# A change to a kernel

A Trainium2 kernel in Tile for eight cores. Each change is traced through the code before it is run; then its result is given, and at the end why.

## The inputs

From the reference program:

~~~python
kernel_name = 'mk_adaln_d1_jaxref_r8_ba6dca'
~~~

The reference program's inputs, by name, type and shape, before any split over the cores:

~~~text
L0_attn_x: bfloat16 [4, 512, 256]
L0_attn_W_in: bfloat16 [256, 256]
L0_attn_W_gate: bfloat16 [1024, 256]
L0_attn_b_gate: bfloat16 [1024]
L0_attn_rms_w: bfloat16 [64]
L0_attn_W_out: bfloat16 [256, 256]
L0_ffn_gate_w: bfloat16 [16, 256]
L0_ffn_w1: bfloat16 [16, 352, 256]
L0_ffn_w2: bfloat16 [16, 256, 176]
L0_ffn_shared_w1: bfloat16 [704, 256]
L0_ffn_shared_w2: bfloat16 [256, 352]
L0_c: bfloat16 [4, 256]
L0_wmod: bfloat16 [256, 1536]
~~~

## The kernel

This version passes the check below.

~~~python
import concourse.bass as bass
from concourse import mybir
from concourse.libnrt import PhysicalAddress
from concourse.replica_groups import get_dma_mask_from_physical
BF = mybir.dt.bfloat16
F32 = mybir.dt.float32
ACT = mybir.ActivationFunctionType
OP = mybir.AluOpType
ENG = mybir.EngineType
B_AXES = ("core_a", "core_b")
def input_shard_spec():
    return {
        "L0_attn_x": (B_AXES, None, None),
        "L0_c": (B_AXES, None),
    }
def kernel(tc, ins, outs):
    nc = tc.nc
    with (
        tc.tile_pool(name="sb", bufs=1) as sb,
        tc.tile_pool(name="wk", bufs=4) as wk,
        tc.tile_pool(name="dr", bufs=1, space=bass.MemoryType.DRAM) as dr,
        tc.tile_pool(name="ps", bufs=6, space=bass.MemoryType.PSUM) as ps,
        tc.tile_pool(name="acc", bufs=1, space=bass.MemoryType.PSUM) as accp,
    ):
        with tc.manual_schedule(engines={ENG.PE, ENG.Activation, ENG.DVE, ENG.Pool, ENG.SP}):
            body(tc, nc, ins, outs, sb, wk, dr, ps, accp)
def body(tc, nc, ins, outs, sb, wk, dr, ps, accp):
    V, S, G, T = nc.vector, nc.scalar, nc.gpsimd, nc.tensor
    x = ins["L0_attn_x"]
    w1 = ins["L0_ffn_w1"]
    w2 = ins["L0_ffn_w2"]
    wmod = ins["L0_wmod"]
    out = outs[0].rearrange("b s f -> (b s) f")
    def bank(name, dt=F32):
        return ps.tile([128, 512 if dt == F32 else 1024], dt, name=name, tag="b")
    zer = sb.tile([128, 512], BF, name="zer")
    V.memset(zer[:], 0.0)
    rows = sb.tile([8, 128], BF, name="rows")
    rmr = sb.tile([1, 128], BF, name="rmr")
    eps6 = sb.tile([128, 1], F32, name="eps6")
    V.memset(eps6[:], 1e-6)
    mhalf = sb.tile([128, 4], F32, name="mhalf")
    V.memset(mhalf[:], -0.5)
    hsel = sb.tile([128, 2], BF, name="hsel")
    V.memset(hsel[:], 0.0)
    V.memset(hsel[0:64, 0:1], 1.0 / 64)
    V.memset(hsel[64:128, 1:2], 1.0 / 64)
    half_v = V.partition_id() % 2
    own_v = bass.ds(half_v * 256, 256)
    own_vt = [bass.ds(half_v * 256 + t * 128, 128) for t in range(2)]
    own_t = nc.tensor.partition_id() % 2
    ident = sb.tile([128, 128], BF, name="ident")
    G.memset(ident[:], 1.0)
    G.affine_select(ident[:], ident[:], pattern=[[-1, 128]], compare_op=OP.is_equal, fill=0.0, base=0, channel_multiplier=1)
    py = [accp.tile([128, 512], F32, name=f"py{t}") for t in range(2)]
    idle = [py[1]]
    def warm(n):
        for _ in range(n):
            T.matmul(idle[0][:, 0:256], zer[:, 0:128], zer[:, 0:256], start=True, stop=True)
    xt = sb.tile([128, 4, 256], BF, name="xt")
    xf = x.rearrange("b s f -> (b s) f")
    nc.sync.dma_start(xt[:, 0:2, :], xf[0:256, :].rearrange("(t p) f -> p t f", p=128))
    S.dma_start(xt[:, 2:4, :], xf[256:512, :].rearrange("(t p) f -> p t f", p=128))
    crow = sb.tile([2, 128], BF, name="crow")
    G.dma_start(crow[:], ins["L0_c"].rearrange("b (k p) -> (b k) p", p=128))
    win = sb.tile([128, 2, 256], BF, name="win")
    wm = sb.tile([128, 2, 1536], BF, name="wm")
    wmr = wmod.rearrange("(k p) n -> p k n", p=128)
    S.dma_start(win[:], ins["L0_attn_W_in"].rearrange("(k p) n -> p k n", p=128))
    S.dma_start(wm[:, :, 0:512], wmr[:, :, 0:512])
    b4 = ins["L0_attn_b_gate"].rearrange("(hf h2 t d) -> hf t h2 d", hf=2, h2=2, t=4)
    for hf in range(2):
        G.dma_start(rows[hf * 4:hf * 4 + 4, :].rearrange("t (h d) -> t h d", h=2), b4[hf])
    G.dma_start(rmr[:].rearrange("o (h d) -> o h d", h=2),
                ins["L0_attn_rms_w"].rearrange("(o d) -> o d", o=1).unsqueeze(1).to_broadcast([1, 2, 64]))
    wgT = sb.tile([128, 2, 1024], BF, name="wgT")
    for hf in range(2):
        nc.sync.dma_start_transpose(wgT[:, :, hf * 512:(hf + 1) * 512], ins["L0_attn_W_gate"][hf * 512:(hf + 1) * 512, :])
    gwT = sb.tile([128, 2, 16], BF, name="gwT")
    won = sb.tile([128, 2, 256], BF, name="won")
    nc.sync.dma_start(wm[:, :, 512:1536], wmr[:, :, 512:1536])
    nc.sync.dma_start(won[:], ins["L0_attn_W_out"].rearrange("(k p) n -> p k n", p=128))
    nc.sync.dma_start_transpose(gwT[:], ins["L0_ffn_gate_w"][:, :])
    sw1T = sb.tile([128, 2, 704], BF, name="sw1T")
    w2f = w2.rearrange("e h i -> (e h) i")
    sw2 = ins["L0_ffn_shared_w2"]
    w2T = sb.tile([128, 16, 256], BF, name="w2T")
    w2tn = sb.tile([128, 2, 16, 48], BF, name="w2tn")
    w2t = sb.tile([128, 6, 256], BF, name="w2t")
    sw2T = sb.tile([128, 3, 256], BF, name="sw2T")
    for k in range(2):
        nc.sync.dma_start(w2tn[:, k], w2.rearrange("e (k p) i -> p k e i", p=128)[:, k, :, 128:176])
    w1f = w1.rearrange("e o h -> (e o) h")
    w1T = [sb.tile([128, 2, 4, 352], BF, name=f"w1T{j}") for j in range(4)]
    for j in range(4):
        nc.sync.dma_start_transpose(
            w1T[j][:].rearrange("p k e o -> p k (e o)"), w1f[j * 1408:(j + 1) * 1408, :])
    nc.sync.dma_start_transpose(sw1T[:], ins["L0_ffn_shared_w1"][:, :])
    nc.sync.dma_start_transpose(sw2T[:, 2, :], sw2[:, 224:352])
    for j in range(2):
        nc.sync.dma_start_transpose(
            w2T[:, 8 * j:8 * j + 8, :].rearrange("p e h -> p (e h)"), w2f[j * 2048:(j + 1) * 2048, 0:128])
    nc.sync.dma_start_transpose(sw2T[:, 0:2, :], sw2[:, 0:256])
    st = sb.tile([128, 4, 6], F32, name="st")
    mv = sb.tile([128, 4, 2], F32, name="mv")
    ve1 = sb.tile([128, 4], F32, name="ve1")
    rs1 = sb.tile([128, 4], F32, name="rs1")
    wup = sb.tile([128, 1], F32, name="wup")
    S.activation(wup[:], eps6[:], ACT.Tanh)
    own_s = bass.ds((S.partition_id() % 2) * 256, 256)
    xm = sb.tile([128, 4, 256], BF, name="xm")
    dg1 = [sb.tile([128, 128], BF, name=f"dg1{t}") for t in range(4)]
    def stats1(tt):
        ts = (2 * tt, 2 * tt + 1)
        sl = slice(2 * tt, 2 * tt + 2)
        for t in ts:
            V.bn_stats(st[:, t, :], xt[:, t, :])
        for t in ts:
            V.bn_aggr(mv[:, t, :], st[:, t, :])
        V.tensor_scalar(ve1[:, sl], mv[:, sl, 1], 1e-5, None, op0=OP.add)
        G.tensor_tensor(rs1[:, sl], ve1[:, sl], mhalf[:, 0:2], op=OP.pow)
    def center_s(t):
        S.activation(xm[:, t, :], xt[:, t, :], ACT.Identity, bias=mv[:, t, 0:1], scale=-1.0)
    def diag1(tt):
        for t in (2 * tt, 2 * tt + 1):
            V.tensor_scalar(dg1[t][:], ident[:], rs1[:, t:t + 1], -1.0, op0=OP.mult, op1=OP.mult)
    warm(10)
    pcr = bank("pcr", BF)
    T.transpose(pcr[:, 0:2], crow[:], ident[0:2, 0:2])
    stats1(0)
    th = sb.tile([128, 2], F32, name="th")
    scl = sb.tile([128, 2], BF, name="scl")
    center_s(0)
    center_s(1)
    S.activation(th[:], pcr[:, 0:2], ACT.Tanh, scale=0.5)
    stats1(1)
    V.scalar_tensor_tensor(scl[:], th[:], 1.0, pcr[:, 0:2], op0=OP.add, op1=OP.mult)
    diag1(0)
    V.tensor_scalar(xm[:, 3, :], xt[:, 3, :], mv[:, 3, 0:1], -1.0, op0=OP.subtract, op1=OP.mult)
    center_s(2)
    wgi = [sb.tile([128, 2, 512], BF, name=f"wgi{i}") for i in range(2)]
    def fuse(hf, m, p):
        for k in range(2):
            T.matmul(p[:], win[:, k, m * 128:(m + 1) * 128],
                     wgT[:, k, hf * 512:(hf + 1) * 512].rearrange("p (h2 t d) -> p t h2 d", h2=2, t=4),
                     start=(k == 0), stop=(k == 1))
        return p
    md = sb.tile([128, 12], F32, name="md")
    hT = sb.tile([128, 2, 512], BF, name="hT")
    rms = sb.tile([128, 1], F32, name="rms")
    bg = sb.tile([128, 2, 4], F32, name="bg")
    bgh = sb.tile([128, 2, 4], F32, name="bgh")
    pt = [[bank("pt") for _ in range(2)] for _ in range(2)]
    def tr1(tt):
        for k in range(2):
            for t in range(2):
                q = 2 * tt + t
                T.matmul(pt[tt][k][:, t * 128:(t + 1) * 128], xm[:, q, k * 128:(k + 1) * 128], dg1[q][:], start=True, stop=True)
    def mod1_v(tt):
        V.tensor_scalar(hT[:, 0, tt * 256:tt * 256 + 256], pt[tt][0][:, 0:256], md[:, 2:3], md[:, 0:1], op0=OP.mult, op1=OP.add)
    def mod1_s(tt):
        S.activation(hT[:, 1, tt * 256:tt * 256 + 256], pt[tt][1][:, 0:256], ACT.Identity, bias=md[:, 1:2], scale=md[:, 3:4])
    f00 = fuse(0, 0, py[0])
    S.copy(wgi[0][:, 0, :], f00[:])
    pm = bank("pm")
    for j in range(4):
        for k in range(2):
            T.matmul(pm[:, j:j + 1], wm[:, k, j * 128:(j + 1) * 128], scl[:, k:k + 1], start=(k == 0), stop=(k == 1))
    V.tensor_scalar(md[:, 0:2], pm[:, 0:2], 0.5, None, op0=OP.mult)
    V.tensor_scalar(md[:, 2:4], pm[:, 2:4], 0.5, 1.0, op0=OP.mult, op1=OP.add)
    tr1(0)
    f01 = fuse(0, 1, bank("pwg"))
    diag1(1)
    mod1_s(0)
    S.copy(wgi[0][:, 1, 0:256], f01[:, 0:256])
    mod1_v(0)
    tr1(1)
    T.transpose(pm[:, 0:4].bitcast(BF), rows[:], ident[0:8, 0:8])
    f1 = [fuse(1, 0, py[1])]
    mod1_s(1)
    mod1_v(1)
    V.tensor_scalar(bgh[:].rearrange("p hf t -> p (hf t)"), pm[:, 0:4].bitcast(BF), 0.5, None, op0=OP.mult)
    V.tensor_copy(bg[:].rearrange("p hf t -> p (hf t)"), pm[:, 0:4].bitcast(BF))
    V.tensor_copy(wgi[0][:, 1, 256:512], f01[:, 256:512])
    def gate(hf, t, sl, n):
        pg = bank("pg")
        for k in range(2):
            T.matmul(pg[:, 0:n], wgi[hf][:, k, t * 128:(t + 1) * 128], hT[:, k, sl], start=(k == 0), stop=(k == 1))
        return pg
    ft = [sb.tile([128, 512], F32, name=f"ft{h}") for h in range(2)]
    it = [sb.tile([128, 512], BF, name=f"it{h}") for h in range(2)]
    ct = [sb.tile([128, 512], BF, name=f"ct{h}") for h in range(2)]
    ic = [sb.tile([128, 512], BF, name=f"ic{h}") for h in range(2)]
    cc = [sb.tile([128, 512], F32, name=f"cc{h}") for h in range(2)]
    ot = [sb.tile([128, 256], BF, name=f"ot{h}") for h in range(2)]
    full, lo, hi = slice(0, 512), slice(0, 256), slice(256, 512)
    def f_gate(hf, sl):
        n = sl.stop - sl.start
        pf = gate(hf, 1, sl, n)
        S.activation(ft[hf][:, sl], pf[:, 0:n], ACT.Tanh, bias=bgh[:, hf, 1:2], scale=0.5)
    def i_gate(hf):
        G.tensor_scalar(ft[hf][:], ft[hf][:], 0.5, 0.5, op0=OP.mult, op1=OP.add)
        pi = gate(hf, 0, full, 512)
        S.activation(it[hf][:], pi[:], ACT.Exp, bias=bg[:, hf, 0:1])
    def c_gate(hf, sl):
        n = sl.stop - sl.start
        pc = gate(hf, 3, sl, n)
        S.activation(ct[hf][:, sl], pc[:, 0:n], ACT.Tanh, bias=bg[:, hf, 3:4])
    def scan_in(hf, sl):
        V.tensor_tensor(ic[hf][:, sl], it[hf][:, sl], ct[hf][:, sl], op=OP.mult)
    def scan(hf, sl):
        V.tensor_tensor_scan(cc[hf][:, sl], ft[hf][:, sl], ic[hf][:, sl],
                             cc[hf][:, 255:256] if sl.start else 0.0, op0=OP.mult, op1=OP.add)
    f_gate(0, lo)
    f1.append(fuse(1, 1, bank("pwg")))
    f_gate(0, hi)
    i_gate(0)
    c_gate(0, full)
    for m in range(2):
        V.tensor_copy(wgi[1][:, m, :], f1[m][:])
    scan_in(0, full)
    scan(0, full)
    f_gate(1, full)
    i_gate(1)
    c_gate(1, full)
    scan_in(1, full)
    scan(1, full)
    pm2 = bank("pm2")
    for i, j in enumerate((4, 5, 10, 11, 6, 7, 8, 9)):
        for k in range(2):
            T.matmul(pm2[:, i:i + 1], wm[:, k, j * 128:(j + 1) * 128], scl[:, k:k + 1], start=(k == 0), stop=(k == 1))
    prm = bank("prm", BF)
    T.transpose(prm[:, 0:1], rmr[:], ident[0:1, 0:1])
    S.activation(md[:, 4:10], pm2[:, 0:6], ACT.Copy, scale=0.5)
    S.activation(md[:, 10:12], pm2[:, 6:8], ACT.Copy, scale=0.5, bias=1.0)
    gg = sb.tile([128, 6], F32, name="gg")
    sg = sb.tile([128, 4], F32, name="sg")
    G.tensor_scalar(sg[:], md[:, 4:8], 0.0, 0.5, op0=OP.is_ge, op1=OP.subtract)
    G.tensor_tensor(gg[:, 0:4], md[:, 4:8], sg[:], op=OP.mult)
    G.tensor_scalar(gg[:, 0:4], gg[:, 0:4], 0.125, 4.0, op0=OP.max, op1=OP.mult)
    G.tensor_tensor(gg[:, 0:4], gg[:, 0:4], sg[:], op=OP.mult)
    wos = sb.tile([128, 2, 256], BF, name="wos")
    woT = sb.tile([128, 2, 256], BF, name="woT")
    sq = [sb.tile([128, 256], BF, name=f"sq{h}") for h in range(2)]
    vv = [sb.tile([128, 4], F32, name=f"vv{h}") for h in range(2)]
    rsc = [sb.tile([128, 4], BF, name=f"rsc{h}") for h in range(2)]
    hh = sb.tile([128, 2, 256], BF, name="hh")
    pos = []
    def ogate(hf, po):
        S.activation(ot[hf][:], po[:, 0:256], ACT.Tanh, bias=bgh[:, hf, 2:3], scale=0.5)
    def meansq(hf):
        p = bank("pms")
        for t in range(2):
            T.matmul(p[:, t * 2:t * 2 + 2], sq[hf][:, t * 128:(t + 1) * 128], hsel[:], start=True, stop=True)
        return p
    def spread(hf, t, p):
        for h2 in range(2):
            T.matmul(p[h2 * 64:h2 * 64 + 64, 0:128],
                     rsc[hf][:, t * 2 + h2:t * 2 + h2 + 1].to_broadcast([128, 64]), ident[:], start=True, stop=True)
    cn = [[sb.tile([128, 128], F32, name=f"cn{h}{t}") for t in range(2)] for h in range(2)]
    tn = [[sb.tile([128, 128], BF, name=f"tn{h}{t}") for t in range(2)] for h in range(2)]
    def normed(hf, t, p):
        V.tensor_tensor(cn[hf][t][:], cc[hf][:, own_vt[t]], p[:, 0:128], op=OP.mult)
        S.activation(tn[hf][t][:], cn[hf][t][:], ACT.Tanh, scale=rms[:])
    def gated(hf, t):
        tl = slice(t * 128, (t + 1) * 128)
        V.tensor_tensor(hh[:, hf, tl], ot[hf][:, tl], tn[hf][t][:], op=OP.mult)
    S.activation(sq[0][:], cc[0][:, own_s], ACT.Square)
    po = [gate(hf, 2, bass.ds(own_t * 256, 256), 256) for hf in range(2)]
    ogate(0, po[0])
    ms0 = meansq(0)
    S.activation(vv[0][:], ms0[:, 0:4], ACT.Identity, bias=eps6[:])
    G.tensor_tensor(rsc[0][:], vv[0][:], mhalf[:], op=OP.pow)
    ogate(1, po[1])
    w2tv = w2tn[:].rearrange("p k e (q c) -> p k (e q) c", q=8)
    for c0, nch in ((0, 4), (4, 2)):
        p = bank("pw2", BF)
        for c in range(c0, c0 + nch):
            for k in range(2):
                o_ = (c - c0) * 256 + k * 128
                T.transpose(p[:, o_:o_ + 128], w2tv[:, k, :, c], ident[:])
        S.copy(w2t[:, c0:c0 + nch, :].rearrange("p c h -> p (c h)"), p[:, 0:256 * nch])
    V.tensor_tensor(sq[1][:], cc[1][:, own_v], cc[1][:, own_v], op=OP.mult)
    V.tensor_copy(rms[:], prm[:, 0:1])
    ms1 = meansq(1)
    pr = [bank("pr") for t in range(2)]
    for t in range(2):
        spread(0, t, pr[t])
    def w_out(d):
        V.tensor_scalar(wos[:, d, :], won[:, d, :], gg[:, d:d + 1], 0.5, op0=OP.mult, op1=OP.mult)
    w_out(0)
    V.tensor_scalar(vv[1][:], ms1[:, 0:4], 1e-6, None, op0=OP.add)
    for t in range(2):
        G.tensor_tensor(rsc[1][:, 2 * t:2 * t + 2], vv[1][:, 2 * t:2 * t + 2], mhalf[:, 0:2], op=OP.pow)
    w_out(1)
    V.reciprocal(gg[:, 4:6], gg[:, 2:4])
    pw = bank("pw", BF)
    for c in range(2):
        for d in range(2):
            T.transpose(pw[:, c * 256 + d * 128:c * 256 + (d + 1) * 128], wos[:, d, c * 128:(c + 1) * 128], ident[:])
    S.copy(woT[:].rearrange("p c d -> p (c d)"), pw[:, 0:512])
    for hf in range(2):
        V.tensor_scalar(ot[hf][:], ot[hf][:], 1.0, None, op0=OP.add)
    for t in range(2):
        normed(0, t, pr[t])
    px = py
    for t in range(2):
        T.matmul(px[t][:, 0:256], ident[:], xt[:, bass.ds(own_t * 2 + t, 1), :].squeeze(1), start=True, stop=False)
    for t in range(2):
        spread(1, t, pr[t])
    pt2 = [[bank("pt2") for _ in range(2)] for _ in range(2)]
    pl = bank("pl")
    idle[0] = pl
    warm(3)
    normed(1, 0, pr[0])
    normed(1, 1, pr[1])
    for hf in range(2):
        for t in range(2):
            gated(hf, t)
    grd = dr.tile([2, 2, 128], F32, name="grd")
    gbr = sb.tile([128, 2, 256], F32, name="gbr")
    G.dma_start(grd[:].rearrange("a k p -> p (a k)"), gg[:, 2:6])
    S.activation(wup[:], eps6[:], ACT.Silu)
    w1t = sb.tile([128, 2, 2, 16, 48], BF, name="w1t")
    def w1_tail(j):
        for k in range(2):
            G.tensor_copy(w1t[:, k, :, 4 * j:4 * j + 4, :],
                          w1T[j][:, k].rearrange("p e (u o) -> p u e o", u=2)[:, :, :, 128:176])
    w1_tail(0)
    w1_tail(1)
    x2 = sb.tile([128, 2, 256], F32, name="x2")
    h2T = sb.tile([128, 2, 256], BF, name="h2T")
    st2 = sb.tile([128, 2, 6], F32, name="st2")
    mv2 = sb.tile([128, 2, 2], F32, name="mv2")
    ve2 = sb.tile([128, 2], F32, name="ve2")
    rs2 = sb.tile([128, 2], F32, name="rs2")
    xn2 = sb.tile([128, 2, 256], BF, name="xn2")
    dg = [sb.tile([128, 128], BF, name=f"dg{t}") for t in range(2)]
    for t in range(2):
        for hf in range(2):
            T.matmul(px[t][:, 0:256], hh[:, hf, t * 128:(t + 1) * 128], woT[:, hf, :], start=False, stop=(hf == 1))
    def ve2_(t):
        V.tensor_scalar(ve2[:, t:t + 1], mv2[:, t, 1:2], 1e-5, None, op0=OP.add)
        G.tensor_tensor(rs2[:, t:t + 1], ve2[:, t:t + 1], mhalf[:, t:t + 1], op=OP.pow)
    def aggr2(t):
        V.bn_aggr(mv2[:, t, :], st2[:, t, :])
        S.activation(xn2[:, t, :], px[t][:, 0:256], ACT.Identity, bias=mv2[:, t, 0:1], scale=-1.0)
    V.bn_stats(st2[:, 0, :], px[0][:, 0:256])
    aggr2(0)
    V.bn_stats(st2[:, 1, :], px[1][:, 0:256])
    ve2_(0)
    aggr2(1)
    ve2_(1)
    G.dma_start(gbr[:].rearrange("p a h -> p (a h)"),
                grd[:].rearrange("a k p -> (a k p)").unsqueeze(0).to_broadcast([128, 512]))
    warm(9)
    for t in range(2):
        tl = slice(t * 128, (t + 1) * 128)
        V.tensor_scalar(dg[t][:], ident[:], rs2[:, t:t + 1], -1.0, op0=OP.mult, op1=OP.mult)
        if t:
            warm(1)
        for k in range(2):
            T.matmul(pt2[t][k][:, 0:128], xn2[:, t, k * 128:(k + 1) * 128], dg[t][:], start=True, stop=True)
    for t in range(2):
        tl = slice(t * 128, (t + 1) * 128)
        V.tensor_scalar(h2T[:, 0, tl], pt2[t][0][:, 0:128], md[:, 10:11], md[:, 8:9], op0=OP.mult, op1=OP.add)
        S.activation(h2T[:, 1, tl], pt2[t][1][:, 0:128], ACT.Identity, bias=md[:, 9:10], scale=md[:, 11:12])
    for t in range(2):
        S.copy(x2[:, t, :], px[t][:, 0:256])
    w1_tail(2)
    w1_tail(3)
    xg = sb.tile([128, 256], F32, name="xg")
    xh = sb.tile([128, 256], BF, name="xh")
    xl = sb.tile([128, 256], BF, name="xl")
    w1tv = w1t[:].rearrange("p k u e (q c) -> p k u (e q) c", q=8)
    G.memset(sw2T[0:32, 2, :], 0.0)
    units = ([("e", e) for e in range(6)] + [("t", c) for c in range(6)] + [("s", 0), ("s", 128)]
             + [("e", e) for e in range(6, 16)] + [("s", 224)])
    groups = [units[u:u + 2] for u in range(0, 25, 2)]
    u_of = {un: i for i, un in enumerate(units)}
    mm = sb.tile([128, 25, 256], BF, name="mm")
    CB = sb.tile([128, 16, 256], BF, name="CB")
    CBt = sb.tile([128, 256], BF, name="CBt")
    def lhs(kind, c, k, up):
        if kind == "s":
            return sw1T[:, k, up * 352 + c:up * 352 + c + 128]
        if kind == "e":
            return w1T[c // 4][:, k, c % 4, up * 176:up * 176 + 128]
        return w1tv[:, k, up, :, c]
    acts = {}
    def first(g, between=None):
        grp = groups[g]
        n = 256 * len(grp)
        pg, pu = bank("pg1"), bank("pu1")
        parts = (slice(0, 128), slice(128, 256)) if g == 0 else (slice(0, 256),)
        for ts in parts:
            for up, p in ((0, pg), (1, pu)):
                if up and between:
                    between()
                for i, (kind, c) in enumerate(grp):
                    for k in range(2):
                        T.matmul(p[:, i * 256 + ts.start:i * 256 + ts.stop], lhs(kind, c, k, up), h2T[:, k, ts],
                                 start=(k == 0), stop=(k == 1))
        sl_ = wk.tile([128, 512], BF, name="sl")
        S.activation(sl_[:, 0:n], pg[:, 0:n], ACT.Silu)
        if g in (2, 4, 6, 8, 10):
            us = wk.tile([128, 512], BF, name="us")
            S.copy(us[:, 0:n], pu[:, 0:n])
            pu = us
        acts[g] = (sl_, pu)
    def glu(g):
        grp = groups[g]
        u0, n = u_of[grp[0]], 256 * len(grp)
        sl_, pu = acts.pop(g)
        V.tensor_tensor(mm[:, u0:u0 + len(grp), :].rearrange("p c t -> p (c t)"), pu[:, 0:n], sl_[:, 0:n], op=OP.mult)
    def weigh(g):
        grp = groups[g]
        u0 = u_of[grp[0]]
        kind, c0 = grp[0]
        if kind == "e":
            V.tensor_tensor(mm[:, u0:u0 + 2, :], mm[:, u0:u0 + 2, :], CB[:, c0:c0 + 2, :], op=OP.mult)
        elif kind == "t":
            V.tensor_tensor(mm[:, u0:u0 + 2, :], mm[:, u0:u0 + 2, :], CBt[:].unsqueeze(1).to_broadcast([128, 2, 256]), op=OP.mult)
    def rhs2(u):
        kind, c = units[u]
        if kind == "s":
            return sw2T[:, {0: 0, 128: 1, 224: 2}[c], :]
        return w2T[:, c, :] if kind == "e" else w2t[:, c, :]
    def second(t, g):
        for un in groups[g]:
            u = u_of[un]
            T.matmul(py[t][:, 0:256], mm[:, u, t * 128:(t + 1) * 128], rhs2(u), start=(u == 6), stop=(u == 24))
    ls = sb.tile([128, 2, 16], F32, name="ls")
    m8 = sb.tile([128, 2, 8], F32, name="m8")
    nm = sb.tile([128, 2], F32, name="nm")
    tz = sb.tile([128, 2, 16], F32, name="tz")
    den = sb.tile([128, 2, 16], F32, name="den")
    ex = sb.tile([128, 2, 16], F32, name="ex")
    sm = sb.tile([128, 2], F32, name="sm")
    cmb = sb.tile([128, 2, 16], BF, name="cmb")
    cmx = sb.tile([128, 2, 16, 8], BF, name="cmx")
    cbT = sb.tile([16, 256], BF, name="cbT")
    cbd = dr.tile([16, 256], BF, name="cbd")
    pct = []
    def logits():
        for t in range(2):
            for k in range(2):
                T.matmul(pl[:, t * 16:(t + 1) * 16], h2T[:, k, t * 128:(t + 1) * 128], gwT[:, k, :], start=(k == 0), stop=(k == 1))
        V.tensor_copy(ls[:].rearrange("p t e -> p (t e)"), pl[:, 0:32])
        for t in range(2):
            V.max(m8[:, t, :], ls[:, t, :])
        V.tensor_scalar(nm[:], m8[:, :, 0], -0.5, None, op0=OP.mult)
        for t in range(2):
            S.activation(tz[:, t, :], ls[:, t, :], ACT.Tanh, bias=nm[:, t:t + 1], scale=0.5)
    def combine_rows():
        pct.append(bank("pct"))
        for t in range(2):
            T.matmul(pct[0][0:16, t * 128:(t + 1) * 128], cmb[:, t, :], ident[:], start=True, stop=True)
    first(0, logits)
    V.tensor_scalar(den[:], tz[:], -1.0, 1.0, op0=OP.mult, op1=OP.add)
    V.reciprocal(den[:], den[:])
    glu(0)
    first(1)
    for t in range(2):
        V.scalar_tensor_tensor(ex[:, t, :], tz[:, t, :], 1.0, den[:, t, :], op0=OP.add, op1=OP.mult, accum_out=sm[:, t:t + 1])
    V.reciprocal(sm[:], sm[:])
    glu(1)
    first(2)
    for t in range(2):
        V.tensor_scalar(ex[:, t, :], ex[:, t, :], sm[:, t:t + 1], None, op0=OP.mult)
    for t in range(2):
        V.scalar_tensor_tensor(cmb[:, t, :], ls[:, t, :], m8[:, t, 5:6], ex[:, t, :], op0=OP.is_ge, op1=OP.mult)
    glu(2)
    first(3, combine_rows)
    V.tensor_copy(cbT[:], pct[0][0:16, 0:256])
    nc.sync.dma_start(cbd[:], cbT[:])
    for j in range(4):
        nc.sync.dma_start(CB[:, 4 * j:4 * j + 4, :], cbd[4 * j:4 * j + 4, :].unsqueeze(0).to_broadcast([128, 4, 256]))
    for t in range(2):
        V.tensor_copy(cmx[:, t], cmb[:, t, :].unsqueeze(2).to_broadcast([128, 16, 8]))
    glu(3)
    first(4)
    pcb = bank("pcb")
    for t in range(2):
        T.matmul(pcb[:, t * 128:(t + 1) * 128], cmx[:, t].rearrange("p e q -> p (e q)"), ident[:], start=True, stop=True)
    S.copy(CBt[:], pcb[:, 0:256])
    glu(4)
    weigh(3)
    first(5)
    glu(5)
    weigh(4)
    first(6)
    glu(6)
    weigh(5)
    V.tensor_tensor(xg[:], x2[:, 1, :], gbr[:, 1, :], op=OP.mult)
    G.tensor_copy(xh[:], xg[:])
    G.tensor_tensor(xl[:], xg[:], xh[:], op=OP.subtract)
    first(7)
    glu(7)
    weigh(0)
    first(8)
    glu(8)
    weigh(1)
    weigh(2)
    second(0, 3)
    first(9)
    glu(9)
    weigh(7)
    second(0, 4)
    second(0, 5)
    second(0, 6)
    first(10)
    glu(10)
    weigh(8)
    second(0, 0)
    second(0, 1)
    first(11)
    weigh(9)
    glu(11)
    second(0, 2)
    second(1, 3)
    T.matmul(py[1][:, 0:256], ident[:], xh[:], start=False, stop=False)
    T.matmul(py[1][:, 0:256], ident[:], xl[:], start=False, stop=False)
    second(0, 7)
    first(12)
    weigh(10)
    glu(12)
    weigh(11)
    for g in (8, 9, 10, 11):
        second(0, g)
    second(1, 4)
    second(0, 12)
    mine = [sb.tile([128, 256], BF, name=f"mine{t}") for t in range(2)]
    every = [sb.tile([128, 8, 256], BF, name=f"every{t}") for t in range(2)]
    outv = out.rearrange("(r a p) f -> a p r f", r=8, p=128)
    cores = [PhysicalAddress.from_phys(p) for p in range(128)]
    by_logical = {pa.to_logical(): pa for pa in cores}
    peers = 16 * 3 + 8 * 4
    def send(cl, t):
        for arm in tc.SwitchCoreId([ENG.Pool], n=128):
            rank = arm.logical % 8
            first_rank = by_logical[arm.logical - rank]
            if rank:
                cl.remote_dma(every[t][:, rank, :], mine[t][:], remote_sem=cl.sems[t], pid=first_rank.pnc,
                              routing_id=first_rank.rid, dma_engine_mask=get_dma_mask_from_physical(arm.pa.phys, first_rank.phys))
            else:
                if t == 0:
                    cl.wait_entry_barrier(synchronizes=[e[:] for e in every])
                cl.wait_inc(cl.sems[t], peers, acquire=[every[t][:]])
    with tc.collective(replica_groups=[list(range(8))], shared_outs=[e[:] for e in every], sems=2) as cl:
        yg = wk.tile([128, 256], F32, name="yg")
        V.tensor_tensor(yg[:], py[0][:, 0:256], gbr[:, 0, :], op=OP.mult)
        V.tensor_tensor(mine[0][:], yg[:], x2[:, 0, :], op=OP.add)
        send(cl, 0)
        for g in (5, 0, 1, 2, 6, 7, 8, 9, 10, 11, 12):
            second(1, g)
        V.tensor_tensor(mine[1][:], py[1][:, 0:256], gbr[:, 0, :], op=OP.mult)
        send(cl, 1)
    pid = nc.sync.partition_id()
    with tc.If(pid == 0):
        for t in range(2):
            nc.sync.dma_start(outv[t][:, 0, :], mine[t][:])
            nc.sync.dma_start(outv[t][:, 1:8, :], every[t][:, 1:8, :])
~~~

## The check

Each version is built for the chip and then run in the instruction-level simulator with its race detector on. The run must end, and the outputs must be finite and agree with the reference within bounds. A version can fail by a data race, a semaphore race, a deadlock, NaN or inf, wrong values, a read of memory that it has not written, or a refusal by the build. The simulator fills memory that was never written with NaN and refuses most reads of bytes that still belong to an earlier tile. Tile gives a tile its slot at its first write; tiles of one tag take their slots in the order in which the code first writes them, while other ready work may be reordered; a deadlock over slots is found when the kernel is built.

## Change 1, to the kernel above

~~~diff
--- before.py
+++ after.py
@@ -139,8 +139,8 @@
     V.tensor_scalar(xm[:, 3, :], xt[:, 3, :], mv[:, 3, 0:1], -1.0, op0=OP.subtract, op1=OP.mult)
     center_s(2)
     wgi = [sb.tile([128, 2, 512], BF, name=f"wgi{i}") for i in range(2)]
-    def fuse(hf, m, p):
-        for k in range(2):
+    def fuse(hf, m, p, ks=(0, 1)):
+        for k in ks:
             T.matmul(p[:], win[:, k, m * 128:(m + 1) * 128],
                      wgT[:, k, hf * 512:(hf + 1) * 512].rearrange("p (h2 t d) -> p t h2 d", h2=2, t=4),
                      start=(k == 0), stop=(k == 1))
@@ -212,9 +212,10 @@
         V.tensor_tensor_scan(cc[hf][:, sl], ft[hf][:, sl], ic[hf][:, sl],
                              cc[hf][:, 255:256] if sl.start else 0.0, op0=OP.mult, op1=OP.add)
     f_gate(0, lo)
-    f1.append(fuse(1, 1, bank("pwg")))
+    f1.append(fuse(1, 1, bank("pwg"), (0,)))
     f_gate(0, hi)
     i_gate(0)
+    fuse(1, 1, f1[1], (1,))
     c_gate(0, full)
     for m in range(2):
         V.tensor_copy(wgi[1][:, m, :], f1[m][:])
@@ -298,7 +299,7 @@
     for c in range(2):
         for d in range(2):
             T.transpose(pw[:, c * 256 + d * 128:c * 256 + (d + 1) * 128], wos[:, d, c * 128:(c + 1) * 128], ident[:])
-    S.copy(woT[:].rearrange("p c d -> p (c d)"), pw[:, 0:512])
+    S.copy(woT[:, 0, :], pw[:, 0:256])
     for hf in range(2):
         V.tensor_scalar(ot[hf][:], ot[hf][:], 1.0, None, op0=OP.add)
     for t in range(2):
@@ -311,12 +312,15 @@
     pt2 = [[bank("pt2") for _ in range(2)] for _ in range(2)]
     pl = bank("pl")
     idle[0] = pl
-    warm(3)
+    for t in range(2):
+        T.matmul(px[t][:, 0:256], hh[:, 0, t * 128:(t + 1) * 128], woT[:, 0, :], start=False, stop=False)
     normed(1, 0, pr[0])
+    S.copy(woT[:, 1, :], pw[:, 256:512])
+    gated(0, 0)
+    gated(0, 1)
     normed(1, 1, pr[1])
-    for hf in range(2):
-        for t in range(2):
-            gated(hf, t)
+    gated(1, 0)
+    gated(1, 1)
     grd = dr.tile([2, 2, 128], F32, name="grd")
     gbr = sb.tile([128, 2, 256], F32, name="gbr")
     G.dma_start(grd[:].rearrange("a k p -> p (a k)"), gg[:, 2:6])
@@ -337,8 +341,7 @@
     xn2 = sb.tile([128, 2, 256], BF, name="xn2")
     dg = [sb.tile([128, 128], BF, name=f"dg{t}") for t in range(2)]
     for t in range(2):
-        for hf in range(2):
-            T.matmul(px[t][:, 0:256], hh[:, hf, t * 128:(t + 1) * 128], woT[:, hf, :], start=False, stop=(hf == 1))
+        T.matmul(px[t][:, 0:256], hh[:, 1, t * 128:(t + 1) * 128], woT[:, 1, :], start=False, stop=True)
     def ve2_(t):
         V.tensor_scalar(ve2[:, t:t + 1], mv2[:, t, 1:2], 1e-5, None, op0=OP.add)
         G.tensor_tensor(rs2[:, t:t + 1], ve2[:, t:t + 1], mhalf[:, t:t + 1], op=OP.pow)
@@ -388,19 +391,16 @@
             return w1T[c // 4][:, k, c % 4, up * 176:up * 176 + 128]
         return w1tv[:, k, up, :, c]
     acts = {}
-    def first(g, between=None):
-        grp = groups[g]
-        n = 256 * len(grp)
-        pg, pu = bank("pg1"), bank("pu1")
-        parts = (slice(0, 128), slice(128, 256)) if g == 0 else (slice(0, 256),)
-        for ts in parts:
-            for up, p in ((0, pg), (1, pu)):
-                if up and between:
-                    between()
-                for i, (kind, c) in enumerate(grp):
-                    for k in range(2):
-                        T.matmul(p[:, i * 256 + ts.start:i * 256 + ts.stop], lhs(kind, c, k, up), h2T[:, k, ts],
-                                 start=(k == 0), stop=(k == 1))
+    def open_group(g):
+        acts[g] = (bank("pg1"), bank("pu1"))
+    def products(g, up, ts=slice(0, 256)):
+        p = acts[g][up]
+        for i, (kind, c) in enumerate(groups[g]):
+            for k in range(2):
+                T.matmul(p[:, i * 256 + ts.start:i * 256 + ts.stop], lhs(kind, c, k, up), h2T[:, k, ts], start=(k == 0), stop=(k == 1))
+    def gate_half(g):
+        n = 256 * len(groups[g])
+        pg, pu = acts[g]
         sl_ = wk.tile([128, 512], BF, name="sl")
         S.activation(sl_[:, 0:n], pg[:, 0:n], ACT.Silu)
         if g in (2, 4, 6, 8, 10):
@@ -408,6 +408,13 @@
             S.copy(us[:, 0:n], pu[:, 0:n])
             pu = us
         acts[g] = (sl_, pu)
+    def first(g, between=None):
+        open_group(g)
+        products(g, 0)
+        if between:
+            between()
+        products(g, 1)
+        gate_half(g)
     def glu(g):
         grp = groups[g]
         u0, n = u_of[grp[0]], 256 * len(grp)
@@ -456,11 +463,22 @@
         pct.append(bank("pct"))
         for t in range(2):
             T.matmul(pct[0][0:16, t * 128:(t + 1) * 128], cmb[:, t, :], ident[:], start=True, stop=True)
-    first(0, logits)
+    t0, t1 = slice(0, 128), slice(128, 256)
+    open_group(0)
+    open_group(1)
+    products(0, 0, t0)
+    products(0, 1, t0)
+    products(1, 0, t0)
+    logits()
+    products(0, 0, t1)
+    products(0, 1, t1)
+    gate_half(0)
     V.tensor_scalar(den[:], tz[:], -1.0, 1.0, op0=OP.mult, op1=OP.add)
     V.reciprocal(den[:], den[:])
     glu(0)
-    first(1)
+    products(1, 0, t1)
+    products(1, 1)
+    gate_half(1)
     for t in range(2):
         V.scalar_tensor_tensor(ex[:, t, :], tz[:, t, :], 1.0, den[:, t, :], op0=OP.add, op1=OP.mult, accum_out=sm[:, t:t + 1])
     V.reciprocal(sm[:], sm[:])
~~~

### Trace

1. The hunks in order.
 - `fuse` gains `ks=(0, 1)`, which selects the `k` matmuls issued.
 - `fuse(1, 1, bank("pwg"), (0,))` now issues only `k=0`. `fuse(1, 1, f1[1], (1,))` follows `i_gate(0)`. This touches one `pwg` bank of tag "b".
 - The copy of `pw` to `woT` covers `woT[:, 0, :]` only, from columns 0:256.
 - `warm(3)` on `pl` goes. Two matmuls into `px[t]` from `hh[:, 0, ...]` and `woT[:, 0, :]` stand in its place. The second `woT` copy follows `normed(1, 0, ...)`, and the `gated` calls are regrouped.
 - The later `px` loop keeps only `hh[:, 1, ...]`, with `stop=True`.
 - `first` is split into `open_group`, `products`, `gate_half` and `first`.
 - The opening of the MLP issues groups 0 and 1 interleaved by token half.

2. The split `fuse`. The `k=0` matmul has `start=True, stop=False` on a whole 512-column bank. PE then runs `f_gate(0, hi)` and the matmuls of `i_gate(0)`, then `k=1` with `start=False`. Does a start in between clear the bits of that bank? Each `gate` call takes its own `bank("pg")`, and two live tiles never share a bank, so the starts fall on other banks. The Trainium skill's PSUM page limits a `first_mm` clear to the 2 KiB bank and the quadrants written, so the partial sum stays open and `k=1` adds to it. `f1.append` still stores the returned `p`, and `f1[1]` is read by `V.tensor_copy(wgi[1][:, m, :], f1[m][:])` after both halves.

3. Slots for that stretch: `pwg` lives from after the first `pg` until its Vector copy, which comes after `c_gate(0, full)`. The gate tiles around it are the lo `pg`, the hi `pg`, the `i` `pg` and the `c` `pg`, so five tiles with `pwg`, against six slots. Each gate tile is read by one ScalarE activation that does not depend on `pwg`. The earlier `pt` and `pm` tiles are released by work traced before. No cycle appears.

4. The `woT` split. `woT` is `[128, 2, 256]`, and the old flat copy put `pw[:, c*256:...]` into `woT[:, c, :]`. The new copies are `woT[:, 0, :]` from 0:256 and `woT[:, 1, :]` from 256:512, so the two halves match the old one. All four transposes into `pw` come before both copies. The reader of `woT[:, 1, :]` is the later loop, after the second copy. `pw` lives longer, but the next first writes of tag "b" are `pl` in `warm(9)` and then `pt2`. With `pr[0]`, `pr[1]` and `pw` live there is room, and `pw` is released by a copy that by data needs only the transposes and is traced before both.

5. The new `px` matmuls. The traced order is now:
 - `T.matmul(px[t][:, 0:256], hh[:, 0, t * 128:(t + 1) * 128], woT[:, 0, :], ...)` for t=0, 1;
 - `normed(1, 0, pr[0])`;
 - the `woT[:, 1, :]` copy;
 - `gated(0, 0)` and `gated(0, 1)`.

 Who writes `hh[:, 0, 0:128]` before the first of these matmuls? `hh` is declared as `sb.tile([128, 2, 256], BF, name="hh")` with no memset. The only writer in the printed code is `gated`: `V.tensor_tensor(hh[:, hf, tl], ot[hf][:, tl], tn[hf][t][:], op=OP.mult)`. Its calls are `gated(0, 0)`, `gated(0, 1)`, `gated(1, 0)` and `gated(1, 1)`, all below the two matmuls. The definition of `gated` stands earlier but executes nothing.

6. Could Tile turn the order round? Dependencies are recorded from the access history in trace order. At the matmul of t=0 that history holds no write of `hh`, so no read-after-write edge exists and PE gets no wait on Vector. When `gated(0, 0)` is traced, it sees the earlier read of `hh[:, 0, 0:128]`, so the edge made is a write-after-read: Vector waits for PE. The required order is thereby recorded backwards. The block also runs under `manual_schedule` with PE and DVE named, and nothing printed moves a write ahead of an earlier-traced read.

7. What do the bytes hold? Tag `hh` in pool `sb` with `bufs=1` has a single tile, so no earlier writer under that tag supplies data. The matmul is the first access of the tile, and a tile receives its slot only at its first write, which is `gated(0, 0)`. So the read meets memory that was never written. Were it to proceed on NaN fill, `px[0]` and `px[1]` would take NaN, then `bn_stats`, `xn2`, `x2` and the outputs. Either way the first fault is the unwritten read. A refusal at build time for a read without a slot, or a cycle between the slot and the write-after-read edge, are other ways the same line could surface; no printed line settles which.

8. The remaining `px` chain. `px[t]` opens with `ident` times `xt` at `start=True`, then gets the two new matmuls, then `hh[:, 1, ...]` with `stop=True`. The flags are consistent and no other tile uses `py` in between, since `idle[0]` is already `pl`. The operand `woT[:, 0, :]` is written by the ScalarE copy traced before. The `hh[:, 1, ...]` reads come after `gated(1, 0)` and `gated(1, 1)`. Only the `hh[:, 0, ...]` read is misplaced.

9. Removal of `warm(3)`: `pl` is then first written by `warm(9)`, still before `pt2`, and its results are overwritten by `logits` with `start=True`. No value depends on the removed matmuls.

10. The MLP opening. `open_group(0)` and `open_group(1)` only call `bank`, and slots come at first write. The first writes are `pg1` of group 0, `pu1` of group 0 and `pg1` of group 1, with `pl` already live: four of six. `pu1` of group 1 comes in `products(1, 1)`, after `gate_half(0)`, making at most five. The four `pt2` tiles are released by the `h2T` writes, which were traced before.

 Coverage of columns:
 - Group 0: t0 and t1 for both `up` values.
 - Group 1: `up=0` by t0 then t1, and `up=1` by the default 0:256.

 Each `k` pair is issued back to back, so a later `start` in the bank clears bits only after the earlier pair is complete, and data survives such a clear. `gate_half` reads `acts[g]` as banks and replaces it with `(sl_, pu)`; `glu` pops that. `first` opens, multiplies and gates in the old order for g from 2 on, with `between` once before `up=1`, as with `combine_rows` in group 3. This part closes.

11. Weighing. The split `fuse`, the split `woT` copy, the slot counts and the interleaved MLP opening hold. The two matmuls on `hh[:, 0, ...]` stand ahead of every write of `hh`, with no edge to put them after. This is certain on every schedule and is met before anything downstream. The forecast is a failure as a read of unwritten memory, with NaN or a builder's refusal as less likely names for the same line.

Verdict before the run: it reads memory that it has not written, or goes out of bounds (chance of passing: 3 in 100).

### Result

The version read memory that it had not written, or went out of bounds.

~~~text
concourse.bass_interp.WorkerFailure: Worker process crashed during simulation: 1 (exit code 1), 2 (exit code 1), 3 (exit code 1), 4 (exit code 1), 5 (exit code 1), 6 (exit code 1), 7 (exit code 1), 8 (exit code 1)
Worker 1 raised RuntimeError: Attempt to read data for sbuf tensor hh_353 (id: 70) accessed memory that's uninitialized
(The other workers' errors are in this exception's `raised`, and on stderr.)
~~~

## Why change 1 failed

Another version passed the same check. Against the failing version:

~~~diff
--- before.py
+++ after.py
@@ -312,12 +312,12 @@
     pt2 = [[bank("pt2") for _ in range(2)] for _ in range(2)]
     pl = bank("pl")
     idle[0] = pl
-    for t in range(2):
-        T.matmul(px[t][:, 0:256], hh[:, 0, t * 128:(t + 1) * 128], woT[:, 0, :], start=False, stop=False)
     normed(1, 0, pr[0])
     S.copy(woT[:, 1, :], pw[:, 256:512])
     gated(0, 0)
     gated(0, 1)
+    for t in range(2):
+        T.matmul(px[t][:, 0:256], hh[:, 0, t * 128:(t + 1) * 128], woT[:, 0, :], start=False, stop=False)
     normed(1, 1, pr[1])
     gated(1, 0)
     gated(1, 1)
~~~

The two matmuls moved into the slot of `warm(3)` read `hh[:, 0, t * 128:(t + 1) * 128]` before anything writes `hh`. The tile is declared as `sb.tile([128, 2, 256], BF, name="hh")` with no memset. Its only writer is `gated`, and all four `gated` calls stand below those matmuls. A read traced before the write gets no edge that makes PE wait for Vector, so the simulator meets unwritten bytes: "sbuf tensor hh_353 (id: 70) accessed memory that's uninitialized". The message does not name the reader; these matmuls are the only reads of `hh` ahead of its writes.

In the kernel before the change, the `px` loop over `hf` followed every `gated` call, and that protected it.

The repair places the two matmuls after `gated(0, 0)` and `gated(0, 1)`, which write both token halves of `hh[:, 0, :]`. Tile then sees a read after a write. This cures the fault; it does not merely silence the check.

The deciding rule comes from the code and the message: for Tile to make PE wait for the write, a matmul's operand must be written earlier in the traced order. On a chip (not run) PE would likely multiply stale SBUF bytes into `px`, and what is computed from `px` would then be wrong.

The trace in hindsight. The forecast was right, by the real cause. Step 5 decided it: it listed the four `gated` calls as the only writers of `hh` and put them all below the two matmuls. No step on the cause is found false. Step 9 overstates one point: `logits` overwrites only columns 0:32 of `pl`, while `warm` writes 0:256; those 32 columns are all that is read, so its conclusion holds. Recounted: five bank tiles around the split `fuse` against six slots holds.

Step 6 guessed at the builder: the backward write-after-read edge is not shown by the message. Step 7 left open a refusal or a cycle at build; the result settles that, since the program was built and simulated. The passing version keeps the split `fuse`, the split `woT` copy and the interleaved groups 0 and 1, so the steps that closed them stand for the simulator. No second fault was named.

To carry over. When an accumulation is split so that part of it is issued earlier, list the writers of each operand of the moved matmul and check that their calls, not merely the helper's definition, stand above it.
